# A change to a kernel

A Trainium2 kernel in raw Bass. Each change is traced through the code before it is run; then its result is given, and at the end why.

## The inputs

From the reference program:

~~~python
kernel_name = 'mk_xattn_ffn_d4_seqx_r4_a3c9ac'
~~~

The reference program's inputs, by name, type and shape:

~~~text
x: float32 [1, 2048, 256]
ctx_768: float32 [1, 1601, 192]
mask_BxS2_bf1: bool [1, 1601]
L0_xattn_Wq: float32 [256, 256]
L0_xattn_bq: float32 [256]
L0_xattn_Wkv: float32 [512, 192]
L0_xattn_bkv: float32 [512]
L0_xattn_Wo: float32 [256, 256]
L0_xattn_bo: float32 [256]
L0_ffn_gate_weight: float32 [16, 256]
L0_ffn_expert_up: float32 [16, 256, 128]
L0_ffn_expert_down: float32 [16, 128, 256]
L0_ffn_shared_up: float32 [256, 512]
L0_ffn_shared_down: float32 [512, 256]
L1_xattn_wq: float32 [256, 256]
L1_xattn_bq: float32 [256]
L1_xattn_wk: float32 [192, 256]
L1_xattn_bk: float32 [256]
L1_xattn_wv: float32 [192, 256]
L1_xattn_bv: float32 [256]
L1_xattn_wo: float32 [256, 256]
L1_xattn_bo: float32 [256]
L1_ffn_router_w: float32 [8, 256]
L1_ffn_w1: float32 [8, 1024, 256]
L1_ffn_b1: float32 [8, 1024]
L1_ffn_w2: float32 [8, 256, 1024]
L1_ffn_b2: float32 [8, 256]
L2_xattn_Wq: float32 [256, 256]
L2_xattn_bq: float32 [256]
L2_xattn_Wk: float32 [256, 192]
L2_xattn_bk: float32 [256]
L2_xattn_Wv: float32 [256, 192]
L2_xattn_bv: float32 [256]
L2_xattn_Wo: float32 [256, 256]
L2_xattn_bo: float32 [256]
L2_ffn_Wg: float32 [256, 8]
L2_ffn_bg: float32 [8]
L2_ffn_We: float32 [8, 256, 256]
L2_ffn_be: float32 [8, 256]
L3_xattn_Wq: float32 [256, 256]
L3_xattn_Wk: float32 [192, 256]
L3_xattn_Wv: float32 [192, 256]
L3_xattn_Wo: float32 [256, 256]
L3_ffn_router_w: float32 [256, 16]
L3_ffn_router_b: float32 [16]
L3_ffn_w_gate: float32 [16, 256, 352]
L3_ffn_w_up: float32 [16, 256, 352]
L3_ffn_w_down: float32 [16, 352, 256]
L3_ffn_sw_gate: float32 [256, 352]
L3_ffn_sw_up: float32 [256, 352]
L3_ffn_sw_down: float32 [352, 256]
~~~

## The kernel

This version passes the check below. Parts that the changes do not touch are left out, as marked.

~~~python
import concourse.bass as bass
from concourse import mybir
from contextlib import ExitStack
T, D, S, DC = 2048, 256, 1601, 192
P = 128
NT = T // P
Q = 512
NQ = T // Q
TPQ = Q // P
NK = (S + P - 1) // P
KREM = S - (NK - 1) * P
NG = 4
# ... lines 13 to 18 left out
TILES = 2 * NT + 7
PLACES = max(16 * CAP, (TILES + 1) * P)
# ... lines 21 to 23 left out
ATT = [dict(dh=16, pw=32, hpg=4, nsub=1), dict(dh=16, pw=32, hpg=4, nsub=1),
       dict(dh=32, pw=64, hpg=2, nsub=2), dict(dh=16, pw=32, hpg=4, nsub=1)]
# ... lines 26 to 29 left out
class Count:
    def __init__(self, sem, n=0):
        self.sem, self.n, self.it, self.per, self.first = sem, n, None, 0, 0
    def loop(self, it, first, per):
        self.it, self.first, self.per, self.start = it, first, per, self.n
    def end(self, trips):
        assert self.n - self.start == self.per, (self.sem, self.n - self.start, self.per)
        self.n, self.it = self.start + trips * self.per, None
    def step(self, more=1):
        self.n += more
    def at(self, back=0):
        v = self.n - back
        assert v > 0, self.sem
        return v if self.it is None or self.per == 0 else (self.it - self.first) * self.per + v
def chunk_of(n, parts):
    return [n * i // parts for i in range(parts + 1)]
def side_schedule(g, hpg, first, last):
# ... lines 47 to 49 left out
    half = units // 2
    late = [("max", (g + 1) % NG, u, c) for u in range(half, units) for c in range(4)] if nxt1 else []
    early = [("max", (g + 2) % NG, u, c) for u in range(half) for c in range(4)] if nxt2 else []
# ... lines 53 to 67 left out
def build(nc, A, out):
# ... lines 69 to 71 left out
    q_parts = nc.dram_tensor("q_parts", [3, D, T], bf16, kind="Internal").ap()
    k_parts = nc.dram_tensor("k_parts", [3, D, S], bf16, kind="Internal").ap()
    x_place = nc.dram_tensor("x_place", [PLACES, D], f32, kind="Internal").ap()
    y_place = nc.dram_tensor("y_place", [PLACES, D], f32, kind="Internal").ap()
    m_parts = nc.dram_tensor("m_parts", [4, NG * TPQ * P], bf16, kind="Internal").ap()
    ctx = ExitStack()
    with ctx:
        def sb(name, shape, dt=f32, stack=ctx):
            return stack.enter_context(nc.sbuf_tensor(name, shape, dt))
# ... lines 81 to 83 left out
        xnT = sb("xn_t", [P, 2, T])
        C0 = sb("ctx_a", [P, S])
        C1 = sb("ctx_b", [DC - P + 1, S])
        ident = sb("ident", [P, P])
        sel16 = sb("sel16", [P, 4])
        sel32 = sb("sel32", [P, 4])
        mask_u8 = sb("mask_u8", [P, NK], u8)
        mask_row_u8 = sb("mask_row_u8", [1, S], u8)
# ... lines 92 to 97 stand in the diff
        rstd = sb("rstd", [P, NT])
        WQ = sb("wq", [P, 2, D])
# ... lines 100 to 107 stand in the diff
            KS = sb("k_stack", [100, 16, S], bf16, att)
            V = sb("v", [P, NK, 512], f32, att)
            PR = [sb(f"probs{i}", [P, 2, Q], f32, att) for i in range(4)]
            QS = [sb(f"q_stack{i}", [100, 4, Q], bf16, att) for i in range(4)]
            OS = [sb(f"o_sum{i}", [P, Q], f32, att) for i in range(2)]
            RD = sb("recip", [P, 16], f32, att)
            RDX = sb("recip_wide", [P, Q], f32, att)
            OT = sb("o_t", [P, NG, Q], f32, att)
# ... lines 116 to 121 left out
        with prj:
            sb("skip", [100, 16, S], bf16, prj)
            sb("skip_v", [P, NK, 512], f32, prj)
            QK = [sb(f"qk{i}", [P, Q], f32, prj) for i in range(2)]
            QR = [sb(f"qk_rest{i}", [P, Q], f32, prj) for i in range(2)]
            QP = [sb(f"qk_part{i}", [P, 3, Q], bf16, prj) for i in range(2)]
        tab, dense, routing, all_l1 = ExitStack(), ExitStack(), ExitStack(), ExitStack()
        with tab:
# ... lines 130 to 137 left out
            count_up = sb("count_up", [P, TILES], f32, tab)
# ... lines 139 to 141 left out
            TF = sb("tile_expert", [P, TILES], f32, tab)
            TE = sb("tile_expert_i", [P, TILES], i32, tab)
            TM = sb("tile_match", [P, TILES], f32, tab)
            TB = sb("tile_match_bias", [P, TILES, 8], f32, tab)
            BT = sb("tile_bias", [P, TILES, 8], f32, tab)
            B1 = sb("b1", [P, 8, 8], f32, tab)
            with dense:
                WU = [sb(f"w_up{i}", [P, 2 * 2 * 352], f32, dense) for i in range(2)]
                WD = [sb(f"w_down{i}", [P, 3, D], f32, dense) for i in range(2)]
                HT = [sb(f"h_t{i}", [P, 3, Q], f32, dense) for i in range(2)]
                SG = [sb(f"silu_gate{i}", [P, Q], f32, dense) for i in range(2)]
# ... lines 153 to 156 left out
            with routing:
# ... lines 158 to 175 left out
                XN = sb("xn", [P, NT, D], f32, routing)
            with all_l1:
                WA = sb("w_all", [P, 8, 2 * NF + NF // P * D], f32, all_l1)
        HA = xnT[:, 0, 0:NF]
        HB = xnT[:, 0, NF:2 * NF]
        XE1 = [xnT[:, 1, i * D:(i + 1) * D] for i in range(2)]
        XT1 = [xnT[:, 1, (2 + i) * D:(3 + i) * D] for i in range(2)]
        YE1 = [xnT[:, 1, (4 + i) * D:(5 + i) * D] for i in range(2)]
        YG1 = [xnT[:, 0, i * D:(i + 1) * D] for i in range(4)]
        PS = ctx.enter_context(nc.psum_tensor("ps", [P, 8, 512], f32))
# ... lines 186 to 191 left out
        s_std = sem("s_std")
        s_xn = sem("s_xn")
        s_xt = sem("s_xt")
        s_xtc = sem("s_xtc")
        s_v = sem("s_v")
# ... lines 197 to 200 left out
        s_pd = [sem(f"s_pd{i}") for i in range(2)]
        s_vj = sem("s_vj")
        s_vc = sem("s_vc")
        s_ks = sem("s_ks")
        s_kst = sem("s_kst")
# ... lines 206 to 237 left out
        s_tr = sem("s_tr")
        s_te = sem("s_te")
# ... lines 240 to 245 left out
        s_up = sem("s_up")
        s_uc = sem("s_uc")
        s_ut = sem("s_ut")
        s_ge = sem("s_ge")
        s_out = sem("s_out")
        HR_FREE, YF_FREE, Y_FREE = 4, 4, 2 * TPQ
# ... lines 252 to 259 left out
        def _(sp):
            fences = [0]
            wpad, kst, pp = Count(s_wpad), Count(s_kst), Count(s_pp)
            pd = [Count(s) for s in s_pd]
            mp, md, pv = Count(s_mp), Count(s_md), Count(s_pv)
            wf = Count(s_y, Y_FREE)
            px, yc, tr = Count(s_px), Count(s_yc), Count(s_tr)
            def load_attention_weights(L):
                a = ATT[L]
                dh, pw, hpg = a["dh"], a["pw"], a["hpg"]
                H = D // dh
                n = 0
                wpad.step()
# ... lines 273 to 293 stand in the diff
                c, g = (t, 0) if isinstance(t, int) else t
                cols = bass.ts(c, Q)
                dst = QS[buf]
                if a["nsub"] == 1:
                    for row, part in enumerate([0, 0, 0, 1, 1, 2]):
                        src = q_parts[part].rearrange("(h d) t -> d h t", d=dh)[:, g * hpg:(g + 1) * hpg, cols]
                        sp.dma_start(dst[row * dh:(row + 1) * dh, :, :], src).then_inc(s_ql[buf], 16)
                else:
                    for row, part in enumerate([0, 0, 0, 1, 1, 2]):
                        src = q_parts[part].rearrange("(h d) t -> d h t", d=dh)[:, g * hpg:(g + 1) * hpg, cols]
                        r = row % 3
                        sp.dma_start(dst[r * dh:(r + 1) * dh, row // 3::2, :], src).then_inc(s_ql[buf], 16)
                sp.dma_start(dst[96:97, :, :], ones_row[:]).then_inc(s_ql[buf], 16)
            def store_max_rows(L, g):
                a = ATT[L]
# ... lines 309 to 316 left out
                src = m_parts[:, 0:units * P].rearrange("r (j x) -> r j x", x=Q)
                sp.dma_start(QS[g][96:100, 0:4:a["nsub"], :], src).then_inc(s_mr, 16)
            sp.dma_start(X[:], A["x"].rearrange("(t p) d -> p t d", p=P)).then_inc(s_in, 16)
            sp.dma_start(C0[:], A["ctx_t"][0:P, :]).then_inc(s_in, 16)
            sp.dma_start(C1[0:DC - P, :], A["ctx_t"][P:DC, :]).then_inc(s_in, 16)
            sp.dma_start(mask_u8[:, 0:NK - 1], A["mask"][:, 0:P * (NK - 1)].rearrange("a (k p) -> p (a k)", p=P),
                         allow_slow_non_contiguous=True).then_inc(s_in, 16)
            sp.dma_start(mask_u8[0:KREM, NK - 1:NK], A["mask"][:, P * (NK - 1):S].rearrange("a p -> p a"),
                         allow_slow_non_contiguous=True).then_inc(s_in, 16)
            sp.dma_start(mask_row_u8[:], A["mask"]).then_inc(s_in, 16)
            load_attention_weights(0)
            fence(sp, fences)
            for L in range(4):
# ... lines 330 to 336 stand in the diff
                    where = q_parts if kind == 0 else k_parts
# ... lines 338 to 358 stand in the diff
                store_max_rows(L, 0)
                pairs = NK * a["hpg"] // 2
                def iteration(it, first, last):
                    for g in range(NG):
                        if not (first and g == 0):
# ... lines 364 to 371 left out
                with sp.Fori(1, NQ - 1) as it:
                    for c, per in ((mp, 4), (md, 64), (pv, NG * pairs)):
                        c.loop(it, 1, per)
                    iteration(it, False, False)
                    for c in (mp, md, pv):
                        c.end(NQ - 2)
# ... lines 378 to 384 left out
                sp.dma_start(GW[:, :, 0:E], A[f"gw{L}"].rearrange("(k p) e -> p k e", p=P),
                             allow_slow_non_contiguous=True).then_inc(s_gl, 16)
                if L >= 2:
                    sp.dma_start(GB[:, 0:E], A[f"gb{L}"].partition_broadcast(P)).then_inc(s_gl, 16)
                if L in (1, 2):
                    sp.dma_start(B2[:], A[f"b2_{L}"]).then_inc(s_gl, 16)
                if L == 1:
                    sp.dma_start(B1[:], A["b1"].rearrange("e p f -> p e f"),
                                 allow_slow_non_contiguous=True).then_inc(s_gl, 16)
                    for e in range(EARLY):
                        sp.dma_start(WA[:, e, 0:2 * NF], A["up1"][e]).then_inc(s_we[e], 16)
                        sp.dma_start(WA[:, e, 2 * NF:], A["down1"][e]).then_inc(s_we[e], 16)
                def load_expert(e, par):
                    def at(name):
                        return A[name][bass.ds(e, 1)].rearrange("a p x -> (a p) x")
# ... lines 400 to 402 left out
                    F = sum(f["ft"]) * (2 if f["gated"] else 1)
                    sp.dma_start(WU[par][:, 0:2 * F], at(f"up{L}")).then_inc(s_w[par], 16)
# ... lines 405 to 410 left out
                if L in (0, 2):
                    for par in range(2):
                        load_expert(par, par)
                    with sp.Fori(1, items // 2) as i:
                        wf.loop(i, 1, 2 * NT)
# ... lines 416 to 419 left out
                        wf.end(items // 2 - 1)
                    wf.step(2 * NT)
                elif L == 1:
# ... lines 423 to 434 left out
                    def next_tile(i, par):
                        tr.step()
                        sp.wait_ge(s_tr, tr.at())
# ... lines 438 to 441 left out
                    with sp.Fori(0, TILES // 2 - 1) as i:
                        loops = ((yc, 2), (tr, 2))
                        for c, per in loops:
                            c.loop(i, 0, per)
# ... lines 446 to 448 left out
                        for c, per in loops:
                            c.end(TILES // 2 - 1)
                    for j in range(TILES - 3, TILES):
                        store_tile(j, j % 2)
                    tr.step(2)
                    wf.step(TILES)
                else:
# ... lines 456 to 480 left out
                    with sp.Fori(1, 8) as i:
                        loops = ((yc, 2 * CT), (tr, 2))
                        for c, per in loops:
                            c.loop(i, 1, per)
                        for par in range(2):
                            tr.step()
                            sp.wait_ge(s_tr, tr.at())
# ... lines 488 to 490 left out
                        for c, per in loops:
                            c.end(7)
# ... lines 493 to 498 left out
        def _(pool):
            fences = [0]
            n = [0]
            ix, px, z = Count(s_ix), Count(s_px), Count(s_z)
            yd, yf = [Count(q) for q in s_yd], Count(s_yf, YF_FREE)
            def link(ins):
                n[0] += 1
# ... lines 506 to 518 stand in the diff
            link(pool.memset(ones_row[:], 1.0))
            link(pool.memset(C1[DC - P:DC - P + 1, :], 1.0))
            link(pool.memset(ident[:], 0.0))
            link(pool.affine_select(out=ident[:], in_=ident[:], compare_op=ALU.not_equal, fill=1.0,
                                    base=0, pattern=[[-1, P]], channel_multiplier=1))
            for m, pw, dh in ((sel16, 32, 16), (sel32, 64, 32)):
                link(pool.memset(m[:], 0.0))
                link(pool.affine_select(out=m[:], in_=m[:], compare_op=ALU.not_equal, fill=1.0, base=-dh,
# ... lines 527 to 532 stand in the diff
                pool.memset(MP[:, 0, :], 0.0).then_inc(s_kst, 1)
                fence(pool, fences)
                fence(pool, fences)
                if L < 3:
                    clear_attention_weights(L + 1)
                link(pool.memset(less[:], 1.0))
# ... lines 539 to 546 left out
                if L in (1, 3):
                    link(pool.memset(zeros[:], 0.0))
                    for i in range(TILES):
# ... lines 550 to 555 left out
                if L in (1, 3):
# ... lines 557 to 566 left out
                    if L == 1:
# ... lines 568 to 573 left out
                        for e in range(EARLY, 8):
                            pool.dma_start(WA[:, e, 0:2 * NF], A["up1"][e]).then_inc(s_we[e], 16)
                            pool.dma_start(WA[:, e, 2 * NF:], A["down1"][e]).then_inc(s_we[e], 16)
# ... lines 577 to 579 left out
                        for par in range(2):
                            yd[par].step(16 * (TILES - TILES // 2 if par == 0 else TILES // 2))
                    else:
                        for par in range(2):
                            yd[par].step(8 * 32)
                    for par in range(2):
                        pool.wait_ge(s_yd[par], yd[par].at())
                    yg = YG1 if L == 1 else [q[:] for q in YG]
                    used = TILES * P if L == 1 else PLACES
# ... lines 589 to 599 left out
        def _(act):
# ... lines 601 to 604 left out
            stat_c, xt, xtc = Count(s_stat), Count(s_xt), Count(s_xtc)
            pj, pp, pc = Count(s_pj), Count(s_pp), Count(s_pc)
            vj = Count(s_vj)
            sc, pv, o, ot, rd, dv = Count(s_sc), Count(s_pv), Count(s_pv), Count(s_ot), Count(s_rd), Count(s_ot)
            lc, ctc = Count(s_lc), Count(s_ct)
            h, dn, hr = Count(s_h), Count(s_y, Y_FREE), Count(s_hr, HR_FREE)
# ... lines 611 to 623 stand in the diff
                dh, pw, hpg, nsub = a["dh"], a["pw"], a["hpg"], a["nsub"]
                npair = hpg // 2
                normalize()
# ... lines 627 to 633 stand in the diff
                    if pp.n > 1:
                        act.wait_ge(s_pp, pp.at(1))
                    pp.step()
                    if kind == 0:
                        act.activation(QK[u % 2][:, 0:n], PS[:, u % 4, 0:n], ACT.Identity,
                                       bias=BQ[:, m:m + 1], scale=1.0).then_inc(s_pc, 1)
                    else:
                        act.activation(QK[u % 2][:, 0:n], PS[:, u % 4, 0:n], ACT.Copy).then_inc(s_pc, 1)
                    if u < NK:
# ... lines 643 to 649 stand in the diff
                    r = key_rows(k)
                    bias = mask_col if L == 3 else None
                    for j in range(npair):
                        b = pair[0] % 2
                        sc.step()
# ... lines 655 to 658 left out
                        act.activation(PR[pair[0] % 4][0:r, :, :], PS[0:r, 2 * b:2 * b + 2, :], ACT.Exp,
                                       bias=mask_col[0:r, k:k + 1] if L == 3 else zero_col[0:r, :],
                                       scale=1.0).then_inc(s_pr, 1)
                        pair[0] += 1
                def copy_sums(g):
# ... lines 664 to 668 left out
                    act.activation(OS[g % 2][:], PS[:, 4, :], ACT.Copy).then_inc(s_os, 1)
                def widen_reciprocals():
# ... lines 671 to 675 left out
                    act.activation(RDX[:, 0:TPQ * P].rearrange("p (a w) -> p a w", w=pw),
                                   RD[:, 0:TPQ * hpg].unsqueeze(2).to_broadcast([P, TPQ * hpg, pw]),
                                   ACT.Copy).then_inc(s_rx, 1)
# ... lines 679 to 687 left out
                with act.Fori(1, NQ - 1) as it:
                    n = NG * NK * npair
                    for c, per in ((sc, n), (pv, n), (o, n), (ot, NG), (rd, NG), (dv, NG)):
                        c.loop(it, 1, per)
                    iteration(False)
                    for c in (sc, pv, o, ot, rd, dv):
                        c.end(NQ - 2)
# ... lines 695 to 704 left out
                if L in (1, 2):
                    for c in range(NQ):
                        ctc.step()
                        act.wait_ge(s_ct, ctc.at())
                        act.activation(combT[:, c * Q:(c + 1) * Q], PS[0:8, c % 2, :], ACT.Copy).then_inc(s_ctc, 1)
                if L == 2:
                    dn.step(4 * NT)
                elif L == 1:
                    def gelu_tile(i, par):
                        ut.step()
                        act.wait_ge(s_ut, ut.at())
                        for q in range(NF // P):
# ... lines 717 to 737 stand in the diff
                    def expert(par):
                        for c in range(NQ):
                            for t, rows in enumerate(ft):
                                h.step()
                                act.wait_ge(s_h, h.at())
# ... lines 743 to 760 left out
                    if L < 3:
                        loops = ((h, 2 * NQ * len(ft)), (dn, 2 * NT))
                        with act.Fori(0, EA // 2) as i:
                            for c, per in loops:
                                c.loop(i, 0, per)
                            expert(0)
                            expert(1)
                            for c, per in loops:
                                c.end(EA // 2)
                        hr.step(EA * NQ * len(ft))
                    else:
                        def routed(par):
                            tr.step()
                            act.wait_ge(s_tr, tr.at())
                            act.activation(XT[par][:], PS[:, 6:8, 0:CAP], ACT.Copy).then_inc(s_te, 1)
                            for t, rows in enumerate(ft):
# ... lines 777 to 783 left out
                        loops = ((h, 2 * len(ft)), (hr, 2 * len(ft)), (tr, 2))
                        with act.Fori(0, 8) as i:
                            for c, per in loops:
                                c.loop(i, 0, per)
                            routed(0)
                            routed(1)
                            for c, per in loops:
                                c.end(8)
                fence(act, fences)
        @block.vector
# ... lines 794 to 800 stand in the diff
            lg, ex = Count(s_lg), Count(s_ex)
            gl = Count(s_gl)
            by = Count(s_by)
            h, sg, dn, y, yf = Count(s_h), Count(s_sg), Count(s_y, Y_FREE), Count(s_y, Y_FREE), Count(s_yf, YF_FREE)
# ... lines 805 to 811 stand in the diff
                dve.wait_ge(s_v, v.at())
            dve.wait_ge(s_in, 6 * 16)
            link(dve.memset(mask_col[:], 0.0))
            for r, lo, hi in ((P, 0, NK - 1), (KREM, NK - 1, NK)):
                link(dve.tensor_copy(mask_col[0:r, lo:hi], mask_u8[0:r, lo:hi]))
                link(dve.tensor_scalar(mask_col[0:r, lo:hi], mask_col[0:r, lo:hi], 1.0, -MASKED,
                                       ALU.subtract, ALU.mult))
            link(dve.tensor_scalar(mask_row[:], mask_row_u8[:], 1.0, -MASKED, ALU.subtract, ALU.mult))
            fence(dve, fences)
            def normalize(keep=False):
# ... lines 822 to 824 left out
                for t in range(NT):
                    last = dve.bn_aggr(mv[:, t, :], stat[:, t, :])
                link(last)
                dve.tensor_scalar(mv[:, :, 1], mv[:, :, 1], EPS, None, ALU.add).then_inc(s_stat, 1)
                std.step()
# ... lines 830 to 846 stand in the diff
            for L in range(4):
                a = ATT[L]
                dh, pw, hpg, nsub = a["dh"], a["pw"], a["hpg"], a["nsub"]
                units = hpg * TPQ
# ... lines 851 to 857 stand in the diff
                    dve.wait_ge(s_pc, pc.at())
                    if kind == 0:
                        link(dve.tensor_scalar(x, x, scale, None, ALU.mult))
                    if pd[u % 2].n > 0:
                        dve.wait_ge(s_pd[u % 2], pd[u % 2].at())
                    pd[u % 2].step(16)
# ... lines 864 to 921 left out
                per = sum(len(s) for g in range(NG) for s in side_schedule(g, hpg, False, False))
                iteration(0, True, False)
                with dve.Fori(1, NQ - 1) as it:
                    loops = ((sj, per), (sf, per), (md, 64), (v, 4 * 3), (rx, NG))
                    for c, p in loops:
                        c.loop(it, 1, p)
                    iteration(it, False, False)
                    for c, p in loops:
                        c.end(NQ - 2)
# ... lines 931 to 1051 left out
                if L == 1:
                    tb = TB[:]
                    link(dve.tensor_tensor(tb, count_up[:].unsqueeze(2).to_broadcast([P, TILES, 8]),
                                           EE[:].unsqueeze(1).to_broadcast([P, TILES, 8]), ALU.is_ge))
# ... lines 1056 to 1059 left out
                    for e in range(8):
                        link(dve.tensor_scalar(TM[:], TF[:], float(e), None, ALU.is_equal))
                        link(dve.tensor_tensor(tb, TM[:].unsqueeze(2).to_broadcast([P, TILES, 8]),
                                               B1[:, e, :].unsqueeze(1).to_broadcast([P, TILES, 8]), ALU.mult))
# ... lines 1064 to 1098 left out
                def expert(e):
                    for c in range(NQ + 1):
                        if c < NQ and f["gated"]:
                            for t, rows in enumerate(ft):
# ... lines 1103 to 1117 left out
                if L == 2:
                    dn.step(4 * NT)
                    with dve.Fori(0, 2) as i:
                        y.loop(i, 0, 32)
                        yf.loop(i, 0, 64)
# ... lines 1123 to 1133 left out
                        y.end(2)
                        yf.end(2)
                elif L == 1:
                    def copy_hidden():
                        for half in range(2):
                            up.step()
                            dve.wait_ge(s_up, up.at())
                            dve.tensor_copy(HA[:, half * 512:(half + 1) * 512], PS[:, half, :]).then_inc(s_uc, 1)
                    def copy_answers(par, fresh):
                        if not fresh:
                            dve.wait_ge(s_yd[par], yd[par].at())
                        yd[par].step(16)
# ... lines 1146 to 1165 stand in the diff
                else:
                    EA = f["EA"]
                    if L < 3:
                        with dve.Fori(0, EA // 2) as i:
                            loops = [(y, 2 * NT), (yf, 2 * NT)]
                            for c, p in loops:
                                c.loop(i, 0, p)
                            expert(i * 2)
                            expert(i * 2 + 1)
                            for c, p in loops:
                                c.end(EA // 2)
                        h.step(EA * NQ * len(ft))
                        dn.step(EA * NT)
                    else:
                        expert(16)
                        def answers(par):
                            if yd[par].n > 0:
                                dve.wait_ge(s_yd[par], yd[par].at())
                            yd[par].step(32)
# ... lines 1185 to 1189 left out
                        def products(par):
                            for t, rows in enumerate(ft):
# ... lines 1192 to 1202 left out
                        with dve.Fori(1, 8) as i:
                            loops = [(y, 2 * CT), (sg, 2 * len(ft)), (h, 2 * len(ft)), (yd[0], 32), (yd[1], 32)]
                            for c, p in loops:
                                c.loop(i, 1, p)
# ... lines 1207 to 1209 left out
                            for c, p in loops:
                                c.end(7)
# ... lines 1212 to 1215 left out
        def _(pe):
            fences = [0]
            mm = pe.matmul
            xn, xtc, wa = Count(s_xn), Count(s_xtc), Count(s_wa)
            pc, vc = Count(s_pc), Count(s_vc)
            ks, ql, mr = Count(s_ks), [Count(s) for s in s_ql], Count(s_mr)
            pr, use, cs, rx, os_, ot, sf, mx = Count(s_pr), Count(s_pr), Count(s_os), Count(s_rx), Count(s_os), Count(s_ot), Count(s_sf), Count(s_mx)
            gl, cb, ctc, yf = Count(s_gl), Count(s_cb), Count(s_ctc), Count(s_yf, YF_FREE)
            w, hr = [Count(s) for s in s_w], Count(s_hr, HR_FREE)
            xe, te, yc = [Count(q) for q in s_xe], Count(s_te), Count(s_yc)
            uc, ge = Count(s_uc), Count(s_ge)
            fence(pe, fences)
            def normalize():
# ... lines 1229 to 1240 stand in the diff
            for L in range(4):
                a = ATT[L]
                dh, pw, hpg, nsub = a["dh"], a["pw"], a["hpg"], a["nsub"]
                npair, units = hpg // 2, hpg * TPQ
                normalize()
# ... lines 1246 to 1252 stand in the diff
                    pc.step()
                    o, cols = PS[:, u % 4, 0:n], slice(m * P, (m + 1) * P)
                    if kind == 0:
                        mm(o, WQ[:, 0, cols], xnT[:, 0, c * Q:c * Q + n], start=True, stop=False)
                        mm(o, WQ[:, 1, cols], xnT[:, 1, c * Q:c * Q + n], start=False, stop=True).then_inc(s_pj, 1)
                    else:
                        mm(o, WK0[:, cols], C0[:, c * Q:c * Q + n], start=True, stop=False)
                        mm(o, WK1[:, cols], C1[:, c * Q:c * Q + n], start=False, stop=True).then_inc(s_pj, 1)
                    if u < NK:
                        if vc.n > 3:
# ... lines 1263 to 1269 stand in the diff
                ks.step(16 * (6 + (16 if L == 3 else 0)))
                pe.wait_ge(s_ks, ks.at())
                for q in range(3):
                    ql[q].step(7 * 16)
                njob, pair, used = [0], [0], [0]
                sel = sel16 if dh == 16 else sel32
                def slot_of(j):
                    return j * nsub
                def side(job):
# ... lines 1279 to 1304 left out
                    if job[0] == "max":
                        _, g, u, c = job
                        j, qt = u // TPQ, u % TPQ
                        for sub in range(nsub):
                            rows = 97 if sub == 0 else 96
                            s = slot_of(j) + sub
                            ks0 = (g * hpg + j) * nsub + sub
                            last = mm(PS[:, bank, 0:CK[c]], QS[g][0:rows, s, qt * P:(qt + 1) * P],
                                      KS[0:rows, ks0, CKO[c]:CKO[c] + CK[c]], start=sub == 0, stop=sub == nsub - 1)
# ... lines 1314 to 1329 left out
                def scores(g, k, j, i):
# ... lines 1331 to 1337 left out
                    for sub in range(nsub):
                        rows = 100 if sub == 0 else 96
                        last = mm(PS[0:r, b + i, :], KS[0:rows, (g * hpg + jj) * nsub + sub, k * P:k * P + r],
                                  QS[g][0:rows, slot_of(jj) + sub, :], start=sub == 0, stop=sub == nsub - 1)
# ... lines 1342 to 1344 left out
                def weigh(g, k):
                    r = key_rows(k)
                    for j in range(npair):
                        use.step()
                        pe.wait_ge(s_pr, use.at())
                        for i in range(2):
                            jj = 2 * j + i
                            last = mm(PS[pw * jj:pw * jj + pw, 4, :],
                                      V[0:r, k, (g * hpg + jj) * pw:(g * hpg + jj) * pw + pw],
# ... lines 1354 to 1359 left out
                def iteration(first, last):
                    njob[0] = 0
                    for g in range(NG):
# ... lines 1363 to 1366 left out
                        for k, slot in enumerate(side_schedule(g, hpg, first, last)):
# ... lines 1368 to 1384 left out
                with pe.Fori(1, NQ - 1) as it:
                    loops = [(mr, 64), (pr, NG * NK * npair), (use, NG * NK * npair), (cs, NG), (os_, NG), (ot, NG), (rx, NG),
                             (sf, njobs), (mx, NG)] + [(c, 7 * 16) for c in ql]
                    for c, p in loops:
                        c.loop(it, 1, p)
                    iteration(False, False)
                    for c, p in loops:
                        c.end(NQ - 2)
# ... lines 1393 to 1404 left out
                for t in range(NT):
                    for k in range(2):
                        last = mm(PS[:, 0, t * E:(t + 1) * E], xnT[:, k, t * P:(t + 1) * P], GW[:, k, 0:E],
# ... lines 1408 to 1433 left out
                def expert(par):
                    F = sum(ft)
                    W = 2 * F if f["gated"] else F
                    w[par].step({0: 32, 3: 48}[L])
                    pe.wait_ge(s_w[par], w[par].at())
                    up = WU[par][:, 0:2 * W].rearrange("p (k f) -> p k f", k=2)
                    for c in range(NQ + 1):
                        if c < NQ:
                            at = 0
                            for t, rows in enumerate(ft):
# ... lines 1444 to 1453 left out
                                for b, off in banks:
                                    for k in range(2):
                                        last = mm(PS[0:rows, b, :], up[:, k, off + at:off + at + rows],
                                                  xnT[:, k, c * Q:(c + 1) * Q], start=k == 0, stop=k == 1)
                                at += rows
                                last.then_inc(s_h, 1)
                        if c >= 1:
# ... lines 1461 to 1463 left out
                            for i in range(TPQ):
# ... lines 1465 to 1469 left out
                                for t, rows in enumerate(ft):
# ... lines 1471 to 1473 left out
                if L == 2:
                    pe.wait_ge(s_yf, yf.at())
                    with pe.Fori(0, 2) as i:
                        loops = [(yf, 64), (w[0], 16), (w[1], 16)]
                        for c, p in loops:
                            c.loop(i, 0, p)
                        for par in range(2):
                            w[par].step(16)
                            pe.wait_ge(s_w[par], w[par].at())
                            for t in range(NT):
# ... lines 1484 to 1486 left out
                                for k in range(2):
                                    last = mm(PS[:, t % 8, :], xnT[:, k, t * P:(t + 1) * P],
                                              WU[par][:, k * 512:(k + 1) * 512], start=k == 0, stop=k == 1)
                                last.then_inc(s_y, 1)
                        for c, p in loops:
                            c.end(2)
                elif L == 1:
                    def rows_in(par):
# ... lines 1495 to 1497 left out
                        for half in range(2):
                            last = pe.transpose(PS[:, 6 + par, half * P:(half + 1) * P],
                                                XE1[par][:, half * P:(half + 1) * P], ident[:])
                        last.then_inc(s_tr, 1)
                    def project(e, par, ahead=1):
                        pe.wait_ge(s_te, te.at(ahead))
# ... lines 1504 to 1507 left out
                        for half in range(2):
                            for k in range(2):
                                w1 = WA[:, bass.ds(e, 1), k * NF + half * 512:k * NF + (half + 1) * 512]
                                last = mm(PS[:, half, :], XT1[par][:, k * P:(k + 1) * P],
                                          w1.rearrange("p a f -> p (a f)"), start=k == 0, stop=k == 1)
                            last.then_inc(s_up, 1)
                    def turn_hidden():
# ... lines 1515 to 1523 left out
                        last.then_inc(s_ut, 1)
# ... lines 1525 to 1539 left out
                    with pe.Fori(1, TILES // 2) as i:
                        loops = [(xe[0], 16), (xe[1], 16), (te, 2), (uc, 4), (ge, 2)]
                        for c, p in loops:
                            c.loop(i, 1, p)
# ... lines 1544 to 1549 left out
                        for c, p in loops:
                            c.end(TILES // 2 - 1)
                    for j in range(TILES - 2, TILES):
                        before, now = expert_of(j - 1), expert_of(j)
                        if j == TILES - 2:
                            rows_in(0)
                        project(now, j % 2, TILES - 1 - j)
                        answer(before, (j - 1) % 2)
                        turn_hidden()
                    answer(expert_of(TILES - 1), 0)
                    yc.step(TILES)
                else:
                    EA = f["EA"]
                    nw = {0: 32, 3: 48}[L]
                    if L < 3:
                        with pe.Fori(0, EA // 2) as i:
                            loops = [(hr, 2 * NQ * len(ft)), (yf, 2 * NT), (w[0], nw), (w[1], nw)]
                            for c, p in loops:
                                c.loop(i, 0, p)
                            expert(0)
                            expert(1)
                            for c, p in loops:
                                c.end(EA // 2)
                    else:
                        expert(0)
                        pe.wait_ge(s_yf, yf.at())
                        def rows_in(par):
                            xe[par].step(32)
                            pe.wait_ge(s_xe[par], xe[par].at())
                            if te.n > 0:
                                pe.wait_ge(s_te, te.at())
                            te.step()
                            for half in range(2):
                                for t in range(CT):
                                    r = P if t < CT - 1 else CLAST
                                    last = pe.transpose(PS[:, 6 + half, t * P:t * P + r],
                                                        XE[par][0:r, t, half * P:(half + 1) * P], ident[0:r, 0:r])
                            last.then_inc(s_tr, 1)
                        def hidden(par):
                            F = sum(ft)
                            w[1 - par].step(nw)
                            pe.wait_ge(s_w[1 - par], w[1 - par].at())
                            pe.wait_ge(s_te, te.at())
                            up = WU[1 - par][:, 0:4 * F].rearrange("p (k f) -> p k f", k=2)
# ... lines 1594 to 1634 left out
def kernel(x, ctx_768, mask_BxS2_bf1, **w):
# ... lines 1636 to 1660 left out
    up = np.concatenate([w["L0_ffn_expert_up"], np.moveaxis(w["L0_ffn_shared_up"].reshape(D, 4, P), 1, 0)])
# ... lines 1662 to 1685 left out
~~~

## The check

Each version is built for the chip and then run in the instruction-level simulator with its race detector on. The run must end, and the outputs must be finite and agree with the reference within bounds. A version can fail by a data race, a semaphore race, a deadlock, NaN or inf, wrong values, a read of memory that it has not written, or a refusal by the build. The simulator fills memory that was never written with NaN and refuses most reads of bytes that still belong to an earlier tile.

## Change 1, to the kernel above

~~~diff
--- before.py
+++ after.py
@@ -92,6 +92,7 @@
         mask_col = sb("mask_col", [P, NK])
         mask_row = sb("mask_row", [1, S], bf16)
         zero_col = sb("zero_col", [P, 1])
+        warm = sb("warm", [P, 1])
         ones_row = sb("ones_row", [1, 4, Q], bf16)
         stat = sb("stat", [P, NT, 6])
         mv = sb("mv", [P, NT, 2])
@@ -100,8 +101,8 @@
         BQ = sb("bq", [P, 2])
         WK0 = sb("wk0", [P, D])
         WK1 = sb("wk1", [DC - P + 1, D])
-        WV0 = sb("wv0", [P, 512])
-        WV1 = sb("wv1", [DC - P + 1, 512])
+        WV0 = sb("wv0", [P, D])
+        WV1 = sb("wv1", [DC - P + 1, D])
         WO = sb("wo", [P, NG, D])
         att = ExitStack()
         with att:
@@ -273,21 +274,33 @@
                 sp.wait_ge(s_wpad, wpad.at())
                 loads = [(WQ[:], A[f"wq{L}"].rearrange("(k p) n -> p k n", p=P)),
                          (WK0[:], A[f"wk{L}"][0:P, :]), (WK1[0:DC - P, :], A[f"wk{L}"][P:DC, :]),
-                         (WV0[:].rearrange("p (h w) -> p h w", w=pw)[:, :, 0:dh],
-                          A[f"wv{L}"][0:P, :].rearrange("p (h w) -> p h w", w=dh)),
-                         (WV1[0:DC - P, :].rearrange("p (h w) -> p h w", w=pw)[:, :, 0:dh],
-                          A[f"wv{L}"][P:DC, :].rearrange("p (h w) -> p h w", w=dh))]
+                         (WV0[:], A[f"wv{L}"][0:P, :]), (WV1[0:DC - P, :], A[f"wv{L}"][P:DC, :])]
                 for j in range(hpg):
                     loads.append((WO[pw * j:pw * j + dh, :, :],
                                   A[f"wo{L}"].rearrange("(g j d) n -> j d g n", g=NG, j=hpg)[j]))
                 if L < 3:
                     loads += [(BQ[:], A[f"bq{L}"].rearrange("(m p) -> p m", p=P)),
                               (WK1[DC - P:DC - P + 1, :], A[f"bk{L}"].rearrange("(a n) -> a n", a=1)),
-                              (WV1[DC - P:DC - P + 1, :].rearrange("p (h w) -> p h w", w=pw)[:, :, 0:dh],
-                               A[f"bv{L}"].rearrange("(a h w) -> a h w", a=1, w=dh)),
+                              (WV1[DC - P:DC - P + 1, :], A[f"bv{L}"].rearrange("(a n) -> a n", a=1)),
                               (WO[dh:dh + 1, 0, :], A[f"bo{L}"].rearrange("(a n) -> a n", a=1))]
                 for dst, src in loads:
                     sp.dma_start(dst, src, allow_slow_non_contiguous=True).then_inc(s_wa, 16)
+            def load_keys(L):
+                dh = ATT[L]["dh"]
+                for i in range(2):
+                    sp.wait_ge(s_pd[i], pd[i].at())
+                kst.step()
+                sp.wait_ge(s_kst, kst.at())
+                kp = k_parts.rearrange("r (h d) s -> r d h s", d=dh)
+                for row, part in enumerate([0, 1, 2, 0, 1, 0]):
+                    if ATT[L]["nsub"] == 1:
+                        dst = KS[row * dh:(row + 1) * dh, :, :]
+                    else:
+                        dst = KS[(row % 3) * dh:(row % 3 + 1) * dh, row // 3::2, :]
+                    sp.dma_start(dst, kp[part]).then_inc(s_ks, 16)
+                if L == 3:
+                    for h in range(16):
+                        sp.dma_start(KS[96:97, h, :], mask_row[:]).then_inc(s_ks, 16)
             def load_queries(L, t, buf):
                 a = ATT[L]
                 dh, hpg = a["dh"], a["hpg"]
@@ -330,7 +343,7 @@
                 a = ATT[L]
                 fence(sp, fences)
                 for u in range(16):
-                    kind, m, c = u // 8, (u // 4) % 2, u % 4
+                    kind, m, c = 1 - u // 8, (u // 4) % 2, u % 4
                     pp.step()
                     sp.wait_ge(s_pp, pp.at())
                     n = Q if kind == 0 else min(Q, S - c * Q)
@@ -338,21 +351,10 @@
                     dst = where[:, m * P:(m + 1) * P, c * Q:c * Q + n].rearrange("r p t -> p r t")
                     sp.dma_start(dst, QP[u % 2][:, :, 0:n]).then_inc(s_pd[u % 2], 16)
                     pd[u % 2].step(16)
+                    if u == 7:
+                        load_keys(L)
                 for i in range(2):
                     sp.wait_ge(s_pd[i], pd[i].at())
-                dh = a["dh"]
-                kst.step()
-                sp.wait_ge(s_kst, kst.at())
-                kp = k_parts.rearrange("r (h d) s -> r d h s", d=dh)
-                for row, part in enumerate([0, 1, 2, 0, 1, 0]):
-                    if a["nsub"] == 1:
-                        dst = KS[row * dh:(row + 1) * dh, :, :]
-                    else:
-                        dst = KS[(row % 3) * dh:(row % 3 + 1) * dh, row // 3::2, :]
-                    sp.dma_start(dst, kp[part]).then_inc(s_ks, 16)
-                if L == 3:
-                    for h in range(16):
-                        sp.dma_start(KS[96:97, h, :], mask_row[:]).then_inc(s_ks, 16)
                 fence(sp, fences)
                 for g in range(3):
                     load_queries(L, (0, g), g)
@@ -506,13 +508,9 @@
                 ins.then_inc(s_const, 1)
                 pool.wait_ge(s_const, n[0])
             def clear_attention_weights(L):
-                a = ATT[L]
-                link(pool.memset(WV0[:], 0.0))
-                link(pool.memset(WV1[:], 0.0))
+                link(pool.memset(WV1[DC - P:DC - P + 1, :], 0.0))
                 link(pool.memset(WK1[DC - P:DC - P + 1, :], 0.0))
                 link(pool.memset(BQ[:], 0.0))
-                v = WV1[DC - P:DC - P + 1, :].rearrange("p (h w) -> p h w", w=a["pw"])
-                link(pool.memset(v[:, :, a["dh"]:a["dh"] + 1], 1.0))
                 pool.memset(WO[:], 0.0).then_inc(s_wpad, 1)
             clear_attention_weights(0)
             link(pool.memset(zero_col[:], 0.0))
@@ -527,6 +525,9 @@
                                         pattern=[[-pw, 4]], channel_multiplier=1))
             fence(pool, fences)
             for L in range(4):
+                dh = ATT[L]["dh"]
+                link(pool.memset(V[:], 0.0))
+                link(pool.memset(V[:].rearrange("p k (h w) -> p k h w", w=ATT[L]["pw"])[:, :, :, dh:dh + 1], 1.0))
                 fence(pool, fences)
                 link(pool.memset(KS[96:100, :, :], 1.0))
                 link(pool.memset(KS[96:97, :, :], 0.0))
@@ -611,13 +612,16 @@
             tr, ut = Count(s_tr), Count(s_ut)
             fence(act, fences)
             def normalize():
+                act.activation(warm[:], zero_col[:], ACT.Sqrt)
                 stat_c.step()
                 act.wait_ge(s_stat, stat_c.at())
                 act.activation(rstd[:], mv[:, :, 1], ACT.Sqrt).then_inc(s_std, 1)
                 for c in range(NQ):
                     xt.step()
                     act.wait_ge(s_xt, xt.at())
-                    act.activation(xnT[:, 1, c * Q:(c + 1) * Q], PS[:, 1, :], ACT.Copy).then_inc(s_xtc, 1)
+                    for half in range(2):
+                        act.activation(xnT[:, half, c * Q:(c + 1) * Q], PS[:, 2 * (c % 2) + half, :],
+                                       ACT.Copy).then_inc(s_xtc, 1)
                 fence(act, fences)
             for L in range(4):
                 a = ATT[L]
@@ -627,7 +631,7 @@
                 scale = 0.25 if dh == 16 else 32.0 ** -0.5
                 vq = []
                 for u in range(16):
-                    kind, m, c = u // 8, (u // 4) % 2, u % 4
+                    kind, m, c = 1 - u // 8, (u // 4) % 2, u % 4
                     n = Q if kind == 0 else min(Q, S - c * Q)
                     pj.step()
                     act.wait_ge(s_pj, pj.at())
@@ -643,7 +647,9 @@
                         vj.step()
                         act.wait_ge(s_vj, vj.at())
                         r = key_rows(u)
-                        act.activation(V[0:r, u, :], PS[0:r, 4 + u % 4, :], ACT.Copy).then_inc(s_vc, 1)
+                        act.activation(V[0:r, u, :].rearrange("p (h w) -> p h w", w=pw)[:, :, 0:dh],
+                                       PS[0:r, 4 + u % 4, 0:D].rearrange("p (h w) -> p h w", w=dh),
+                                       ACT.Copy).then_inc(s_vc, 1)
                 fence(act, fences)
                 pair = [0]
                 def exps(k):
@@ -717,21 +723,13 @@
                             last = act.activation(HB[:, q * P:(q + 1) * P], PS[:, 2 + q // 4, q % 4 * P:(q % 4 + 1) * P],
                                                   ACT.Gelu, bias=BT[:, bass.ds(i, 1), q], scale=1.0)
                         last.then_inc(s_ge, 1)
-                    def copy_rows(par):
-                        tr.step()
-                        act.wait_ge(s_tr, tr.at())
-                        act.activation(XT1[par], PS[:, 6 + par, 0:D], ACT.Copy).then_inc(s_te, 1)
-                    copy_rows(0)
                     with act.Fori(0, TILES // 2) as i:
-                        loops = ((ut, 2), (tr, 2))
-                        for c, per in loops:
-                            c.loop(i, 0, per)
+                        ut.loop(i, 0, 2)
                         for par in range(2):
-                            copy_rows(1 - par)
                             gelu_tile(i * 2 + par, par)
-                        for c, per in loops:
-                            c.end(TILES // 2)
+                        ut.end(TILES // 2)
                     gelu_tile(TILES - 1, 0)
+                    tr.step(TILES)
                     dn.step(TILES)
                 else:
                     job = [0]
@@ -794,7 +792,7 @@
         def _(dve):
             fences = [0]
             v = Count(s_v)
-            std, xt, xtc = Count(s_std), Count(s_xt), Count(s_xtc)
+            std, xn = Count(s_std), Count(s_xn)
             pc, pd = Count(s_pc), [Count(s) for s in s_pd]
             sj, md = Count(s_sj), Count(s_md)
             os_ = Count(s_os)
@@ -805,7 +803,7 @@
             sf, rx = Count(s_sf), Count(s_rx)
             yd = [Count(q) for q in s_yd]
             ix, yg = Count(s_ix), [Count(q) for q in s_yg]
-            up, ut = Count(s_up), Count(s_ut)
+            up, tr = Count(s_up), Count(s_tr)
             def link(ins):
                 ins.then_inc(s_v, 1)
                 v.step()
@@ -830,17 +828,14 @@
                 dve.wait_ge(s_std, std.at())
                 link(dve.reciprocal(rstd[:], rstd[:]))
                 for c in range(NQ):
-                    if c >= 1:
-                        dve.wait_ge(s_xt, xt.at())
                     for i in range(TPQ):
                         t = c * TPQ + i
                         last = dve.tensor_scalar(XN[:, t, :], X[:, t, :], mv[:, t, 0:1], rstd[:, t:t + 1],
                                                  ALU.subtract, ALU.mult)
                     last.then_inc(s_xn, 1)
-                    xt.step()
-                    dve.wait_ge(s_xt, xt.at())
-                    dve.tensor_copy(xnT[:, 0, c * Q:(c + 1) * Q], PS[:, 0, :]).then_inc(s_xtc, 1)
+                    xn.step()
                     if keep:
+                        dve.wait_ge(s_xn, xn.at())
                         tiles = X[:, c * TPQ:(c + 1) * TPQ, :]
                         link(dve.tensor_tensor(tiles, tiles, XN[:, c * TPQ:(c + 1) * TPQ, :], ALU.add))
                 fence(dve, fences)
@@ -851,7 +846,7 @@
                 scale = 0.25 if dh == 16 else 32.0 ** -0.5
                 normalize()
                 for u in range(16):
-                    kind, c = u // 8, u % 4
+                    kind, c = 1 - u // 8, u % 4
                     n = Q if kind == 0 else min(Q, S - c * Q)
                     x, r, p = QK[u % 2][:, 0:n], QR[u % 2][:, 0:n], QP[u % 2]
                     pc.step()
@@ -1146,20 +1141,31 @@
                         y.step()
                         dve.wait_ge(s_y, y.at())
                         dve.tensor_copy(YE1[par], PS[:, 4 + par, 0:D]).then_inc(s_yc, 1)
+                    def copy_rows(par):
+                        tr.step()
+                        dve.wait_ge(s_tr, tr.at())
+                        dve.tensor_copy(XT1[par], PS[:, 6 + par, 0:D]).then_inc(s_te, 1)
+                    copy_rows(0)
+                    copy_rows(1)
                     copy_hidden()
-                    copy_hidden()
-                    copy_answers(0, True)
-                    copy_hidden()
-                    copy_answers(1, True)
-                    with dve.Fori(1, TILES // 2) as i:
-                        loops = [(up, 4), (y, 2), (yd[0], 16), (yd[1], 16)]
+                    for par in range(2):
+                        copy_rows(par)
+                        copy_hidden()
+                        copy_answers(par, True)
+                    with dve.Fori(1, TILES // 2 - 1) as i:
+                        loops = [(up, 4), (y, 2), (yd[0], 16), (yd[1], 16), (tr, 2)]
                         for c, p in loops:
                             c.loop(i, 1, p)
                         for par in range(2):
+                            copy_rows(par)
                             copy_hidden()
                             copy_answers(par, False)
                         for c, p in loops:
-                            c.end(TILES // 2 - 1)
+                            c.end(TILES // 2 - 2)
+                    copy_rows(0)
+                    for par in range(2):
+                        copy_hidden()
+                        copy_answers(par, False)
                     copy_answers(0, False)
                     dn.step(TILES)
                     fetched(L)
@@ -1229,12 +1235,12 @@
                 for c in range(NQ):
                     xn.step()
                     pe.wait_ge(s_xn, xn.at())
-                    if xtc.n > 0:
-                        pe.wait_ge(s_xtc, xtc.at())
+                    if xtc.n > 2:
+                        pe.wait_ge(s_xtc, xtc.at(2))
                     xtc.step(2)
                     for half in range(2):
                         for i in range(TPQ):
-                            last = pe.transpose(PS[:, half, i * P:(i + 1) * P],
+                            last = pe.transpose(PS[:, 2 * (c % 2) + half, i * P:(i + 1) * P],
                                                 XN[:, c * TPQ + i, half * P:(half + 1) * P], ident[:])
                     last.then_inc(s_xt, 1)
                 fence(pe, fences)
@@ -1246,7 +1252,7 @@
                 wa.step(16 * (9 + hpg if L < 3 else 5 + hpg))
                 pe.wait_ge(s_wa, wa.at())
                 for u in range(16):
-                    kind, m, c = u // 8, (u // 4) % 2, u % 4
+                    kind, m, c = 1 - u // 8, (u // 4) % 2, u % 4
                     n = Q if kind == 0 else min(Q, S - c * Q)
                     if pc.n > 3:
                         pe.wait_ge(s_pc, pc.at(3))
@@ -1263,7 +1269,7 @@
                             pe.wait_ge(s_vc, vc.at(3))
                         vc.step()
                         r = key_rows(u)
-                        o, ks_ = PS[0:r, 4 + u % 4, :], slice(u * P, u * P + r)
+                        o, ks_ = PS[0:r, 4 + u % 4, 0:D], slice(u * P, u * P + r)
                         mm(o, C0[:, ks_], WV0[:], start=True, stop=False)
                         mm(o, C1[:, ks_], WV1[:], start=False, stop=True).then_inc(s_vj, 1)
                 fence(pe, fences)
~~~

### Trace

1. Hunks in order.
- SBUF: new `warm` [P,1]; `WV0`/`WV1` go from 512 to D=256 columns.
- SP weights: `wv`/`bv` are loaded unpadded; new `load_keys` (`s_pd`, `s_kst`, `s_ks`, `KS`, `k_parts`).
- SP projection loop: K first (`kind = 1 - u // 8`), with `load_keys` at `u == 7`.
- Pool: only row 64 of `WV1` is cleared; two `V` memsets per layer come before the first layer fence.
- ACT normalize: a Sqrt into `warm`; both halves of `xnT` are copied from banks `2*(c%2)+half`.
- ACT projection: K first; `V` is written at strided head columns.
- ACT layer 1: `copy_rows` removed, `tr.step(TILES)` added.
- DVE: counters `xn`, `tr` replace `xt`, `xtc`, `ut`; no copy in normalize; K first; `copy_rows` in layer 1.
- PE: transposes use four banks with `xtc.at(2)`; K first; V products are 256 wide.

2. Space and `warm`. `warm` adds 4 bytes per partition and the two `WV` tensors lose 2048, so space shrinks. `zero_col` is written by Pool with `link` before Pool's opening fence, and ACT's `fence(act, fences)` precedes `normalize`. `warm` has no reader. Its successive writes are all on ACT, with normalize's closing fence between them. sqrt(0) is 0, so no NaN arises.

3. V weights. The load list still has WQ, WK0, WK1, WV0, WV1 (5), plus hpg, plus 4 for L<3. PE's `wa.step(16 * (9 + hpg if L < 3 else 5 + hpg))` therefore still matches. Is any row of `WV1` unwritten? Rows 0 to 63 come by DMA. Row 64 is memset, and for L<3 overwritten by `bv` after `wait_ge(s_wpad)`. That increment follows the linked memsets, so L=3 reads zeros there. `WV0` is fully loaded, and for the next layer only after Pool has passed the attention fences. Closed.

4. V contents. Formerly the ones column came from `C1`'s ones row times a 1.0 in `WV1`. Now Pool writes 0 over `V` and 1.0 at column dh of each head: 512/32 = 16 heads, or 512/64 = 8. ACT writes `[:, :, 0:dh]` from 256 PSUM columns: 16×16 or 8×32. The result matches the old layout, and the last chunk writes and reads only its r rows. The second memset waits for the first through `link`, and ACT writes after the layer's first fence, which Pool reaches only when both are done. PSUM holds 256 fp32 in one bank, and an SBUF memset is legal on Pool.

5. `V` memset against other tenants of the bytes. The `att` stack shares space with `tab`, `dense`, `routing` and `all_l1`. Does Pool reach the memset while layer L-1 is still running? ACT prints a fence at the end of the layer body; Pool's end of layer (589-599) is left out, but a barrier needs its part.
The live tenant before the first fence is `XN`, in `routing`: DVE writes it and PE reads it in normalize, beside these memsets. Is `XN` under `V`? `KS` takes 16·1601·2 = 51232 bytes and `V` 13·512·4 = 26624, so `V` is about [51232, 77856) from the start of `att`, ignoring padding. `XN` takes 16384 bytes after `tab` and the scratch of lines 158-175, which are left out.
`WA` is 8·4096·4 = 131072 bytes and is allocated after `tab` alone. `WA[:, e]` for e < EARLY is loaded by SP ahead of the rest, while Pool loads e ≥ EARLY later. That split suggests `routing` data sits beyond the early experts (16384 bytes each), but the value of EARLY and any offset are not printed. No overlap is shown by the printed lines. This stays the open risk.

6. Normalize banks. c=0 uses banks 0,1; c=1 uses 2,3; c=2 uses 0,1. PE's `xtc.n` is 0, 2, 4, 6 on the first call. There is no wait at 0 and 2; at c=2 the wait is for 2, at c=3 for 4. ACT increments `s_xtc` twice per c in order, so 2 means both c=0 banks are read. On the next call c=0 waits for 6, already met. ACT on c reads a bank pair that PE is not writing. The skill's PSUM page makes two engines on one bank and quadrant an error; here the pairs are disjoint. Closed by `pe.wait_ge(s_xtc, xtc.at(2))`.

7. DVE normalize. `xn.step()` runs every c, so the count follows the four `s_xn` increments per call. With `keep`, DVE waits on `s_xn` before reading `XN`, which covers the same-engine read after write. PE only reads `XN`. The next rewrite of `XN` follows a fence.

8. K first. PE, ACT, DVE and SP all use `1 - u // 8`. For K at c=3, n = 65 everywhere. At u=7 four stores on each `s_pd` have been issued, and `load_keys` waits for both full totals before reading `k_parts`. `s_kst` comes from Pool's MP memset, after the linked `KS` memsets and independent of u≥8, so no cycle appears. `KS` rows 0 to 95 are written while the `prj` buffers in use lie past the `skip` tensors, and `XN`'s readers passed the fence. For L=3 the mask row overwrites the zeroed row 96 after `s_kst`. Query stores go to `q_parts`, another tensor. PE's `ks.step` still sees 6 or 22 DMAs.

9. Layer 1 counts, TILES = 39. DVE rows: 2 + 2 + 17·2 + 1 = 39. Hidden: 1 + 2 + 34 + 2 = 39, so `up` runs 6, then 74 after the loop, then 78. Answers: 2 + 34 + 2 + 1 = 39. `yd` is 16 each before the loop and 288 after; the finals are 320 and 304. Loop deltas equal their declared periods. ACT's `ut` is 38 + 1, and its `tr.step(39)` replaces 39 waits for later use in layer 3.

10. Layer 1 order. DVE's sequence is rows0, rows1, hidden0, rows2, hidden1, ans0, rows3, hidden2, ans1; middle trip i=9: rows20, hidden19, ans18, rows21, hidden20, ans19; end: rows38, hidden37, ans36, hidden38, ans37, ans38. PE's printed tail is `rows_in(0)` for 38, project 37, answer 36, turn 37, project 38, answer 37, turn 38, answer 38. DVE's waits follow that issue order. PE's loop covers 36 tiles, so the left-out prologue holds tile 0 and rows 0 and 1, which fits. `project(37, ahead 1)` needs te at 38, given by rows37, earlier on DVE. No cycle is found.

11. `XT1` reuse. rows(j+1) overwrites the slot that project(j-1) reads. hidden(j-1) comes earlier on DVE and waits `s_up` for both halves, the second being the last reader. PSUM bank 6+par is rewritten for row j+1 only after project(j-1) waited for `s_te` at j. `HA` is safe because project(j) follows turn(j-1) on PE. `s_te` gets DVE increments in layer 1 and ACT ones in layer 3, with fences between.

12. Weighing. Counts, banks and slot reuse close. The riskiest new access is the `V` memset beside the live `XN`, whose address depends on left-out lines; `link` and the layer fence close its order against ACT's writes. If `XN` did overlap, a data race in layer 0 would come first. Nothing printed establishes that, so the forecast is a pass with that reservation.

Verdict before the run: it passes the check (chance of passing: 77 in 100).

### Result

The version passed the check.

## Why change 1 passed

A near version failed with a data race:

~~~text
RaceCondition: Single-core race (core 0)
READ(xn) without proper synchronization with prior op WRITE(xn) which is DVE instruction #5797, but this READ is only synchronized with DVE instructions through #5796.
Prior Instruction I-19388 : DVE TensorScalarPtr wait:S[s_v]>=632 out=[dt.float32@xn_set:[[4096, 128], [1, 256]]] in=[dt.float32@x_res_set:[[4096, 128], [1, 256]], dt.float32@mv_set:[[32, 128], [1, 1]], dt.float32@rstd_set:[[16, 128], [1, 1]]] op0=AluOpType.subtract reverse0=False op1=AluOpType.mult reverse1=False apply_transpose=False is_tensor_scalar_addr=False is_scalar_tensor_tensor=False is_tensor_tensor_scan=False negate_second_output=False 
[cut]
~~~

From that version to this one:

~~~diff
--- before.py
+++ after.py
@@ -793,5 +793,5 @@
             fences = [0]
             v = Count(s_v)
-            std = Count(s_std)
+            std, xn = Count(s_std), Count(s_xn)
             pc, pd = Count(s_pc), [Count(s) for s in s_pd]
             sj, md = Count(s_sj), Count(s_md)
@@ -834,5 +834,7 @@
                                                  ALU.subtract, ALU.mult)
                     last.then_inc(s_xn, 1)
+                    xn.step()
                     if keep:
+                        dve.wait_ge(s_xn, xn.at())
                         tiles = X[:, c * TPQ:(c + 1) * TPQ, :]
                         link(dve.tensor_tensor(tiles, tiles, XN[:, c * TPQ:(c + 1) * TPQ, :], ALU.add))
~~~

The weak place is DVE's read of `XN` in `normalize(keep=True)`. DVE writes four `XN` tiles per c, then reads them in `tensor_tensor(tiles, tiles, XN[...], ALU.add)`.

The passing kernel protected this indirectly. DVE waited on `s_xt` for its `xnT` copy, and PE increments `s_xt` only after it has waited on `s_xn`. The change moves that copy to ACT, so the `s_xt` wait goes too.

The near version had nothing in its place. The message names a WRITE(xn) by DVE #5797 and a READ synchronized only through #5796. The prior instruction is a `subtract` then `mult` on an `xn` tile, which is the normalize `tensor_scalar`. It carries `wait:S[s_v]>=632`, so it is likely the first of a c's four writes. The reader's own line is cut off; the differing lines make it likely the `keep` addition.

`dve.wait_ge(s_xn, xn.at())` restores the order. `s_xn` rises once per c, on the last of the four writes, and `xn.step()` runs every c, with or without `keep`.

The deciding rule is from the Trainium skill's VectorE page: the DRAIN does not make a same-engine read after write safe, and a semaphore does. Message and page agree. The near version on a chip: not run.

The trace in hindsight. The forecast was right. Step 7 decided it: it matched `xn` to four `s_xn` increments per call and named the wait before the `keep` read. Step 12 instead ranked the `V` memset as riskiest.

The recounts of steps 5, 6, 8, 9, 10 and 11 agree with the code.

Step 5 rested on left-out lines: where `XN` sits after the scratch, and the value of EARLY. Steps 10 and 11 also leaned on PE's left-out prologue, loop body and `rows_in` lines. The pass settles the step 5 doubt for the simulator: no race between the `V` memsets and `XN` was reported.

To carry over. When a copy moves to another engine, list the waits removed with it and check whether a later read on the old engine used them to order that engine's own earlier writes.
